# Feed stage: path masks broadcast through DRAM by DMA instead of by matmul, with hidden activations masked in place and three rotating hidden PSUM banks

A Trainium2 kernel in raw Bass, reviewed for correctness before it was run.

## The reference

~~~python
import numpy as np
import jax
import jax.numpy as jnp
def _softmax(x, axis=-1):
    return jax.nn.softmax(x, axis=axis)
def _gelu(x):
    return jax.nn.gelu(x, approximate=True)
def _silu(x):
    return jax.nn.silu(x)
def _sigmoid(x):
    return jax.nn.sigmoid(x)
def _layernorm(x, axis=-1, eps=1e-05):
    m = jnp.mean(x, axis=axis, keepdims=True)
    v = jnp.var(x, axis=axis, keepdims=True)
    return (x - m) / jnp.sqrt(v + eps)
def _scatter_add(tgt, idx, src, axis=0):
    return tgt.at[idx].add(src)
def _segment_sum(src, seg, n):
    return jax.ops.segment_sum(src, seg, n)
kernel_name = 'mk_seq_postln_d1_jaxref_r4_b7ea01'
def setup_inputs(seed: int=0):
    np.random.seed(seed)
    _w = jnp.asarray
    def _L0_attn_setup():
        import jax, jax.numpy as jnp
        import numpy as np
        key = jax.random.key(seed)
        k1, k2, k3 = jax.random.split(key, 3)
        B, S, D, N = (2, 512, 256, 16)
        H = D // N
        x = jax.random.normal(k1, (B, S, D), dtype=jnp.float32)
        W_qkv = jax.random.normal(k2, (N, D, 3 * H), dtype=jnp.float32) / np.sqrt(D).astype(np.float32)
        W_out = jax.random.normal(k3, (N, H, D), dtype=jnp.float32) / np.sqrt(D).astype(np.float32)
        return {'x': x, 'W_qkv': W_qkv, 'W_out': W_out}
    _L0_attn_in = _L0_attn_setup()
    def _L0_ffn_setup():
        import jax, jax.numpy as jnp
        import numpy as np
        B, S, D = (4, 512, 256)
        P = 9
        DM = D // 4
        EPS = 1e-05
        def _mix(x, mix_kernel):
            xp = jnp.pad(x, ((0, 0), (1, 1), (0, 0)))
            return mix_kernel[0] * xp[:, :-2] + mix_kernel[1] * xp[:, 1:-1] + mix_kernel[2] * xp[:, 2:]
        def _layernorm(h, gamma, beta):
            mu = jnp.mean(h, axis=-1, keepdims=True)
            var = jnp.var(h, axis=-1, keepdims=True)
            return (h - mu) * jax.lax.rsqrt(var + EPS) * gamma + beta
        key = jax.random.key(seed)
        ks = jax.random.split(key, 12)
        sc_in = 1.0 / np.sqrt(D)
        sc_mid = 1.0 / np.sqrt(DM)
        return {'x': jax.random.normal(ks[0], (B, S, D), dtype=jnp.float32), 'mix_kernel': jax.random.normal(ks[1], (3, D), dtype=jnp.float32) * 0.5, 'W1': jax.random.normal(ks[2], (P, D, DM), dtype=jnp.float32) * sc_in, 'b1': jnp.zeros((P, DM), dtype=jnp.float32), 'W2': jax.random.normal(ks[3], (P, DM, D), dtype=jnp.float32) * sc_mid, 'b2': jnp.zeros((P, D), dtype=jnp.float32), 'Wo1': jax.random.normal(ks[4], (D, DM), dtype=jnp.float32) * sc_in, 'bo1': jnp.zeros((DM,), dtype=jnp.float32), 'Wo2': jax.random.normal(ks[5], (DM, P), dtype=jnp.float32) * sc_mid, 'bo2': jnp.zeros((P,), dtype=jnp.float32), 'gamma': jnp.ones((D,), dtype=jnp.float32), 'beta': jnp.zeros((D,), dtype=jnp.float32)}
    _L0_ffn_in = _L0_ffn_setup()
    _d = {'L0_attn_x': _L0_attn_in['x'], 'L0_attn_W_qkv': _L0_attn_in['W_qkv'], 'L0_attn_W_out': _L0_attn_in['W_out'], 'L0_ffn_mix_kernel': _L0_ffn_in['mix_kernel'], 'L0_ffn_W1': _L0_ffn_in['W1'], 'L0_ffn_b1': _L0_ffn_in['b1'], 'L0_ffn_W2': _L0_ffn_in['W2'], 'L0_ffn_b2': _L0_ffn_in['b2'], 'L0_ffn_Wo1': _L0_ffn_in['Wo1'], 'L0_ffn_bo1': _L0_ffn_in['bo1'], 'L0_ffn_Wo2': _L0_ffn_in['Wo2'], 'L0_ffn_bo2': _L0_ffn_in['bo2'], 'L0_ffn_gamma': _L0_ffn_in['gamma'], 'L0_ffn_beta': _L0_ffn_in['beta']}
    _x0 = _d['L0_attn_x']
    _d['L0_attn_x'] = jax.random.normal(jax.random.fold_in(jax.random.key(seed), 1), (8, 1024, 256), dtype=_x0.dtype)
    del _x0
    return _d
def reference(L0_attn_x, L0_attn_W_qkv, L0_attn_W_out, L0_ffn_mix_kernel, L0_ffn_W1, L0_ffn_b1, L0_ffn_W2, L0_ffn_b2, L0_ffn_Wo1, L0_ffn_bo1, L0_ffn_Wo2, L0_ffn_bo2, L0_ffn_gamma, L0_ffn_beta):
    def _L0_attn_ref(x, W_qkv, W_out):
        import jax, jax.numpy as jnp
        import numpy as np
        B, S, D = x.shape
        head_dim = W_qkv.shape[-1] // 3
        qkv = jnp.einsum('bsd,ndh->bnsh', x, W_qkv)
        q, k, v = jnp.split(qkv, 3, axis=-1)
        scale = jnp.asarray(1.0 / np.sqrt(head_dim), dtype=x.dtype)
        attn = jnp.einsum('bnqh,bnkh->bnqk', q, k) * scale
        mask = jnp.asarray(-10000000000.0, dtype=x.dtype) * (1.0 - jnp.tril(jnp.ones((S, S), dtype=x.dtype)))
        attn = jax.nn.softmax(attn + mask, axis=-1)
        out = jnp.einsum('bnqk,bnkh->bnqh', attn, v)
        out = out.reshape(B, -1, S)
        return jnp.einsum('bds,nhd->bsd', out, W_out)
    def _L0_ffn_ref(x, mix_kernel, W1, b1, W2, b2, Wo1, bo1, Wo2, bo2, gamma, beta):
        import jax, jax.numpy as jnp
        import numpy as np
        B, S, D = (4, 512, 256)
        P = 9
        DM = D // 4
        EPS = 1e-05
        def _mix(x, mix_kernel):
            xp = jnp.pad(x, ((0, 0), (1, 1), (0, 0)))
            return mix_kernel[0] * xp[:, :-2] + mix_kernel[1] * xp[:, 1:-1] + mix_kernel[2] * xp[:, 2:]
        def _layernorm(h, gamma, beta):
            mu = jnp.mean(h, axis=-1, keepdims=True)
            var = jnp.var(h, axis=-1, keepdims=True)
            return (h - mu) * jax.lax.rsqrt(var + EPS) * gamma + beta
        x_mixed = _mix(x, mix_kernel)
        h = jnp.einsum('bsd,pdm->bspm', x_mixed, W1) + b1
        stacked_paths = jnp.einsum('bspm,pmd->bspd', h, W2) + b2
        scores = jnp.tanh(x_mixed @ Wo1 + bo1) @ Wo2 + bo2
        idx = jnp.argmax(scores, axis=-1)
        weights = jax.nn.one_hot(idx, P, dtype=stacked_paths.dtype)
        collapsed = jnp.einsum('bspd,bsp->bsd', stacked_paths, weights)
        return _layernorm(x + collapsed, gamma, beta)
    x = L0_attn_x
    x = _layernorm(x + _L0_attn_ref(x, L0_attn_W_qkv, L0_attn_W_out), axis=-1)
    x = _layernorm(x + _L0_ffn_ref(x, L0_ffn_mix_kernel, L0_ffn_W1, L0_ffn_b1, L0_ffn_W2, L0_ffn_b2, L0_ffn_Wo1, L0_ffn_bo1, L0_ffn_Wo2, L0_ffn_bo2, L0_ffn_gamma, L0_ffn_beta), axis=-1)
    return x
_drawn_inputs = setup_inputs
def setup_inputs(seed=0):
    import zlib
    import numpy as np
    out = dict(_drawn_inputs(seed))
    spreads = {'L0_ffn_b1': (0.0, 0.1),
     'L0_ffn_b2': (0.0, 0.1),
     'L0_ffn_bo1': (0.0, 0.1),
     'L0_ffn_bo2': (0.0, 0.1),
     'L0_ffn_gamma': (1.0, 0.2),
     'L0_ffn_beta': (0.0, 0.1)}
    factors = {}
    for name, (base, spread) in spreads.items():
        noise = np.random.default_rng([zlib.crc32(name.encode()), seed]).standard_normal(out[name].shape)
        drawn = base * np.exp(spread * noise) if base else spread * noise
        out[name] = jnp.asarray(drawn.astype(out[name].dtype))
    for name, factor in factors.items():
        out[name] = (out[name] * factor).astype(out[name].dtype)
    return out
~~~

## The kernel before

This version passed the check below.

Parts that the change does not touch are left out, as marked.

~~~python
from contextlib import ExitStack
import concourse.bass as bass
from concourse import mybir
ALU = mybir.AluOpType
ACT = mybir.ActivationFunctionType
AX_X = mybir.AxisListType.X
F32 = mybir.dt.float32
BF16 = mybir.dt.bfloat16
P = 128
BATCH, SEQ, D = 8, 1024, 256
HEADS, HD = 16, 16
KC = D // P
TILES = SEQ // P
CHUNK = 512
CHUNKS = SEQ // CHUNK
CT = CHUNK // P
QUAD = 4
QUADS = HEADS // QUAD
SLOTS = BATCH * QUADS
PARTS = 3
TERMS = [(0, 0), (0, 1), (0, 2), (1, 0), (1, 1), (2, 0)]
TROWS = len(TERMS) * HD
MROWS = TROWS + PARTS
SCALE = 0.25
NEG = -4.0e10
LOWEST = -3.0e38
TWO_ONES = 1.0019378662109375
VW = 28
OW = 2 * HD
VBLOCKS = QUAD * VW // HD
VBLOCK = (0, 2, 3, 5)
RUNS = 64
LANES = P // HD
QI = SEQ // RUNS
SENDS = QUAD + 2
PATHS, DM = 9, 64
WEIGHT_DMAS = 16 * (4 + 3 * KC + 2 * ((PATHS + 1) * DM // P - 1) + 5)
PIECE = [(0, 1, 2, 3), (4, 5, 6, 7)]
EPS = 1e-5
UNITS = [((0,), 5), ((1,), 7), ((0, 1, 2, 3), 0), ((3,), 6), ((2,), 7), ((2,), 4), ((3,), 4), ((2,), 5),
         ((0,), 7), ((2,), 6), ((1,), 5), ((3,), 5), ((0,), 4), ((0,), 6), ((0, 1, 2, 3), 1), ((2, 3), 3),
         ((1,), 6), ((0, 1), 3), ((2, 3), 2), ((1,), 4), ((3,), 7), ((0, 1), 2)]
TURN = 2
assert UNITS[TURN][1] == 0
NU = len(UNITS)
RBANKS = 2
LOADS = 16 * (2 * len(TERMS) + 1)
AHEAD = 5
STEPS_IN = 8
def identity(eng, tile, done):
    eng.memset(tile[:, :], 0.0).then_inc(done, 1)
    eng.wait_ge(done, 1)
    eng.affine_select(out=tile[:, :], in_=tile[:, :], compare_op=ALU.not_equal, fill=1.0,
                      base=0, pattern=[[-1, P]], channel_multiplier=1).then_inc(done, 1)
def vblocks(vq):
    return vq[:, :, :, :, :].rearrange("p j t n v -> p j t (n v)")
def v_quads(v_rows, b):
    return v_rows[b].rearrange("t p v -> (t p v)").rearrange("(j p x) -> j p x", j=QUADS, p=P)
def load_piece(sp, quads, qk_parts, v_rows, b, j, first, end):
    qs, ks, vq, loaded = quads
    for d in range(first, end):
# ... lines 62 to 73 left out
class Maxima:
    def __init__(self, nc, ctx, consts, quads):
        def sem(name):
            return ctx.enter_context(nc.semaphore(name))
        self.ident, self.ident16, self.mask16 = consts
        self.qs, self.ks = quads[0], quads[1]
        self.mx = ctx.enter_context(nc.sbuf_tensor("a_mx", [P, 2, QUAD, TILES], F32))
        self.mrow = ctx.enter_context(nc.sbuf_tensor("a_mrow", [QUAD * TILES, PARTS, P], BF16))
        self.mrest = ctx.enter_context(nc.sbuf_tensor("a_mrest", [QUAD * TILES, P], F32))
        self.causal = ctx.enter_context(nc.sbuf_tensor("a_causal", [P, SEQ], F32))
# ... lines 84 to 103 left out
    def span(self, unit, i):
# ... lines 105 to 110 left out
        return [unit.rearrange("p k q -> p (k q)")[:, 0:width]]
    def rows(self, pe, unit, j, i):
        heads, qt = UNITS[i]
        q = slice(qt * P, (qt + 1) * P)
# ... lines 115 to 124 left out
    def make_causal(self, pool):
# ... lines 126 to 128 left out
        pool.affine_select(out=causal[:, SEQ - P:SEQ], in_=causal[:, SEQ - P:SEQ], compare_op=ALU.is_ge,
                           fill=NEG, base=0, pattern=[[-1, P]], channel_multiplier=1).then_inc(self.causal_made, 1)
    def take(self, dve, unit, shown, v, e, i):
        heads, qt = UNITS[i]
# ... lines 133 to 146 left out
    def split(self, dve, ps_x, v):
        mrow, mrest, max_split = self.mrow, self.mrest, self.max_split
        dve.wait_ge(self.max_t, v + 1)
        dve.wait_ge(self.max_sent, 16 * PARTS * v)
        dve.tensor_scalar(mrow[:, 0, :], ps_x, -1.0, None, ALU.mult).then_inc(max_split, 1)
        dve.wait_ge(max_split, 4 * v + 1)
        dve.scalar_tensor_tensor(out=mrest[:, :], in0=ps_x, scalar=-1.0, in1=mrow[:, 0, :],
                                 op0=ALU.mult, op1=ALU.subtract).then_inc(max_split, 1)
        dve.wait_ge(max_split, 4 * v + 2)
        dve.tensor_copy(mrow[:, 1, :], mrest[:, :]).then_inc(max_split, 1)
# ... lines 157 to 164 left out
def project_stage(nc, x, w_qkv, qk_parts, v_rows, residual, maxima, weights, stored, head, inputs,
                  consts, quads):
    with ExitStack() as ctx:
        def sb(name, shape, dt):
            return ctx.enter_context(nc.sbuf_tensor(name, shape, dt))
        def pb(name, shape, dt):
            return ctx.enter_context(nc.psum_tensor(name, shape, dt))
        def sem(name):
            return ctx.enter_context(nc.semaphore(name))
# ... lines 174 to 182 left out
        QKM = 2 * HEADS * HD // P
        HPC = P // HD
# ... lines 185 to 229 left out
        with nc.Block() as block:
            @block.sync
            def _(sp):
# ... lines 233 to 243 left out
                PLAN = {(2, 0): (0, 0, 3), (2, 1): (0, 3, 6), (3, 0): (0, 6, 9), (3, 1): (0, 9, 13),
# ... lines 245 to 267 left out
            def _(pool):
# ... lines 269 to 271 left out
                pool.affine_select(out=mask16[:, :, :], in_=mask16[:, :, :], compare_op=ALU.is_ge, fill=NEG,
                                   base=0, pattern=[[0, QUAD], [-1, P]], channel_multiplier=1).then_inc(const_done, 1)
                pool.wait_ge(ident_done, 2)
                pool.tensor_copy(ident16[:, :], ident[:, :]).then_inc(const_done, 1)
# ... lines 276 to 353 left out
            def _(act):
                def keep_x(b, c, k):
                    act.wait_ge(xt_made, KC * (b * CHUNKS + c) + k + 1)
                    act.activation(x_t[:, c, k, :], ps_t[:, :], ACT.Copy).then_inc(xt_kept, 1)
                    if k == KC - 1 and not (isinstance(b, int) and b == BATCH - 1):
                        load_x(act, b + 1, c)
                def high(u, c, m):
                    act.wait_ge(qk_made, u * QKM + m + 1)
                    act.activation(parts[:, c, m, 0, :], ps_qk[:, m, :], ACT.Copy).then_inc(hi_done, 1)
                def middle(u, c, m):
                    act.wait_ge(rest_done, u * QKM + m + 1)
                    act.activation(parts[:, c, m, 1, :], rest[:, m, :], ACT.Copy).then_inc(mid_done, 1)
                def keep_v(u, c, r):
                    act.wait_ge(v_made, 2 * u + r + 1)
# ... lines 368 to 413 left out
                for qk in range(2):
                    pack(lambda to, of: act.activation(to, of, ACT.Copy), qk, 1).then_inc(w_packed[1], 1)
                act.wait_ge(ones_done, CHUNKS)
                turn(0, False)
# ... lines 418 to 422 left out
            def _(pe):
                pe.wait_ge(ident_done, 2)
                def transposes(b, c, k):
# ... lines 426 to 431 left out
                    ins.then_inc(xt_made, 1)
                def rows(v, i):
                    if not v and not i:
                        pe.wait_ge(loaded[0], LOADS)
# ... lines 436 to 499 left out
                def output_sums():
                    pe.wait_ge(weights_loaded, WEIGHT_DMAS)
                    pe.wait_ge(sum_ones, 1)
                    WC = HEADS * HD // P
# ... lines 504 to 513 left out
class Residual:
    def __init__(self, nc, ctx, inputs, x, heads_out):
        def sb(name, shape):
            return ctx.enter_context(nc.sbuf_tensor(name, shape, F32))
        def sem(name):
            return ctx.enter_context(nc.semaphore(name))
        self.x_in, self.a_in, _ = inputs
        self.x, self.heads_out = x, heads_out
        self.sums_rows = nc.dram_tensor("sums_rows", (BATCH, HEADS, SEQ), F32).ap()
        self.part_rows = nc.dram_tensor("part_rows", (HEADS, SEQ), F32).ap()
        self.aw_rows = nc.dram_tensor("aw_rows", (BATCH, SEQ, D), F32).ap()
# ... lines 525 to 578 left out
    def spread_inv(self, sp, b):
# ... lines 580 to 585 left out
        for r in range(LANES):
            sp.dma_start(self.inv_in[r * HD:(r + 1) * HD, :, :, :].rearrange("h n t i -> h n (t i)"),
                         spread[r].broadcast_to((HD, HEADS, P))).then_inc(self.inv_loaded, 16)
    def add_tiles(self, pool, b, tiles):
        pool.wait_ge(self.in_loaded, 16 * (LANES + 1) * (b + 1))
# ... lines 591 to 608 left out
class Head:
    def __init__(self, nc, ctx):
        def sb(name, shape):
            return ctx.enter_context(nc.sbuf_tensor(name, shape, F32))
        def sem(name):
            return ctx.enter_context(nc.semaphore(name))
# ... lines 615 to 648 left out
    def scale(self, pool):
# ... lines 650 to 652 left out
        pool.wait_ge(self.rs_done, 1)
        pool.tensor_tensor(self.nb_a[:, :], self.nm_a[:, :], self.rs_a[:, :], ALU.mult).then_inc(self.nb_done, 1)
    def normalize(self, dve):
        dve.wait_ge(self.aw_loaded[0], 16)
# ... lines 657 to 677 left out
    def mix(self, dve, banks, mixk):
# ... lines 679 to 683 left out
        for k in range(KC):
# ... lines 685 to 688 left out
            dve.scalar_tensor_tensor(out=self.mixa[:, k, :], in0=self.x1_t[:, k, 1:SEQ + 1],
                                     scalar=mixk[:, 1, k:k + 1], in1=self.mixa[:, k, :],
                                     op0=ALU.mult, op1=ALU.add).then_inc(self.chain, 1)
            dve.wait_ge(self.chain, 3 + k)
            dve.scalar_tensor_tensor(out=self.xm[:, k, :], in0=self.x1_t[:, k, 2:SEQ + 2],
                                     scalar=mixk[:, 2, k:k + 1], in1=self.mixa[:, k, :],
                                     op0=ALU.mult, op1=ALU.add).then_inc(self.xm_done, 1)
def attend_stage(nc, qk_parts, v_rows, residual, maxima, head, mixk, stored, consts, quads):
    with ExitStack() as ctx:
        def sb(name, shape, dt):
            return ctx.enter_context(nc.sbuf_tensor(name, shape, dt))
        def pb(name, shape, dt):
            return ctx.enter_context(nc.psum_tensor(name, shape, dt))
        def sem(name):
            return ctx.enter_context(nc.semaphore(name))
# ... lines 704 to 706 left out
        STEPS = [(0, 0), (0, 3), (0, 1), (0, 2), (1, 1), (1, 0), (1, 5), (1, 4), (1, 7), (1, 3), (1, 6), (1, 2)]
        NST = len(STEPS)
        GROUPS = [(0,), (1,), (2,), (3,), (4, 5), (6, 7), (8, 9), (10, 11)]
        UNIT_AT = [0, 2.5, 4, 7.5, 8, 11.5, 13, 16, 18.5, 20, 22.5, 24.5, 26.5, 28, 30.5, 33, 35.5, 38.5, 40, 42.5, 44, 47]
        OUT_AT = [5, 10, 14, 21, 25, 33, 41, 47]
        KEEP_AT = (29, 6)
        PB = 4
        BANKS = 3
# ... lines 715 to 731 left out
        with nc.Block() as block:
# ... lines 733 to 854 left out
            def _(pe):
                def rows(v, j, i):
                    pe.wait_ge(maxima.rows_max, NU * v + i - 1)
                    if i == TURN + 2:
# ... lines 859 to 923 left out
def feed_stage(nc, residual, head, weights, w_loaded, out):
    with ExitStack() as ctx:
        def sb(name, shape, dt):
            return ctx.enter_context(nc.sbuf_tensor(name, shape, dt))
        def pb(name, shape, dt):
            return ctx.enter_context(nc.psum_tensor(name, shape, dt))
        def sem(name):
            return ctx.enter_context(nc.semaphore(name))
        w1_sb, w2_sb, wo2_sb, bias, mixk, row = weights
        PATHS, DM = w1_sb.shape[2] - 1, w1_sb.shape[3]
        MC = w2_sb.shape[1]
        LAST = MC - 1
        X2 = DM + PATHS
        ones = sb("f_ones", [P, P], F32)
        gb = sb("f_gb", [P, 2, D], F32)
        bo2_sb = sb("f_bo2", [P, PATHS], F32)
        prio = sb("f_prio", [P, PATHS], F32)
        ident = sb("f_ident", [P, P], F32)
        ident16 = sb("f_ident16", [P, P], BF16)
        widen = sb("f_widen", [P, PATHS + 1, DM], BF16)
        aw = [sb(f"f_aw{e}", [P, TILES, D], F32)[:, :, :] for e in range(2)]
        x1 = [head.x1, sb("f_x1", [P, TILES, D], F32)[:, :, :]]
        xm = [head.xm, sb("f_xm", [P, KC, SEQ], F32)[:, :, :]]
        x1_t, mixa, half = head.x1_t, head.mixa, head.half
        st_a, mv_a, ve_a, rs_a, nm_a, nb_a = head.st_a, head.mv_a, head.ve_a, head.rs_a, head.nm_a, head.nb_a
        hid = sb("f_hid", [P, MC, CHUNK], F32)
        hm = sb("f_hm", [P, 2, MC, CHUNK], F32)
        sc = sb("f_sc", [P, CT, PATHS], F32)
        eq = sb("f_eq", [P, CT, PATHS], F32)
        best = sb("f_best", [P, 2, CT], F32)
        pick = sb("f_pick", [P, CT, PATHS], BF16)
        pick_t = sb("f_pick_t", [P, CHUNK], BF16)
        y = sb("f_y", [P, CT, D], F32)
        z = sb("f_z", [P, CT, D], F32)
        xb = sb("f_xb", [P, CT, D], F32)
        st_b = sb("f_st_b", [P, CT, 6], F32)
        mv_b = sb("f_mv_b", [P, CT, 2], F32)
        ve_b = sb("f_ve_b", [P, CT], F32)
        rs_b = sb("f_rs_b", [P, 2, CT], F32)
        nm_b = sb("f_nm_b", [P, CT], F32)
        nb_b = sb("f_nb_b", [P, CT], F32)
        res = sb("f_res", [P, 2, CT, D], F32)
        ps_t = pb("f_ps_t", [P, 2, CHUNK], F32)
        ps_h = pb("f_ps_h", [P, 2, CHUNK], F32)
        ps_k = pb("f_ps_k", [P, CHUNK], F32)
        ps_o = pb("f_ps_o", [P, 2, 2, D], F32)
        ps_c = pb("f_ps_c", [P, CHUNK], F32)
        ps_pick = ps_c[:, CHUNK // 2:CHUNK].bitcast(BF16)
        mask_banks = [ps_h[:, 0, :], ps_h[:, 1, :], ps_k[:, :], ps_h[:, 1, :], ps_k[:, :]]
        const_done = sem("f_const_done")
        pool_const = sem("f_pool_const")
        ones_done = sem("f_ones_done")
        bcast_made = sem("f_bcast_made")
        bcast_kept = sem("f_bcast_kept")
        aw_loaded = head.aw_loaded
# ... lines 979 to 988 left out
        h_made = sem("f_h_made")
        h_kept = sem("f_h_kept")
        sc_made = sem("f_sc_made")
        picked = sem("f_picked")
        pick_made = sem("f_pick_made")
        pick_kept = sem("f_pick_kept")
        k_made = sem("f_k_made")
        hm_done = sem("f_hm_done")
        o_made = sem("f_o_made")
        y_done = sem("f_y_done")
        xb_done = sem("f_xb_done")
        carrier = sem("f_carrier")
        res_done = sem("f_res_done")
        stored = sem("f_stored")
        def norms(b, c, last):
            return 5 * b - (0 if c and not last else 1 if c else 3)
        TAIL = 1 + 5 * (BATCH - 1)
        def turns(eng, turn, *between):
            for e in range(2):
# ... lines 1008 to 1015 left out
        with nc.Block() as block:
# ... lines 1017 to 1045 left out
                    store(BATCH - 1, c)
                sp.wait_ge(stored, 16 * CHUNKS * BATCH)
            @block.gpsimd
            def _(pool):
                pool.memset(ones[:, :], 1.0).then_inc(ones_done, 1)
                identity(pool, ident, const_done)
                pool.memset(widen[:, :, :], 0.0).then_inc(pool_const, 1)
                pool.memset(pick_t[:, :], 0.0).then_inc(pool_const, 1)
                for p in range(PATHS):
                    pool.memset(prio[:, p:p + 1], float(PATHS - p)).then_inc(pool_const, 1)
                pool.wait_ge(const_done, 2)
                pool.tensor_copy(ident16[:, :], ident[:, :]).then_inc(pool_const, 1)
                pool.wait_ge(pool_const, 3 + PATHS)
                pool.affine_select(out=widen[:, :, :], in_=widen[:, :, :], compare_op=ALU.not_equal, fill=1.0,
                                   base=0, pattern=[[-1, PATHS + 1], [0, DM]], channel_multiplier=1)\
                    .then_inc(pool_const, 1)
                def rsqrt(count, ve, rs, k):
                    pool.wait_ge(ve_done, count)
                    pool.tensor_tensor(rs, ve, half[:, 0:k], ALU.pow).then_inc(rs_done, 1)
                def scale_a(before):
                    rsqrt(before + 1, ve_a[:, :], rs_a[:, :], TILES)
                    pool.wait_ge(rs_done, before + 1)
                    pool.tensor_tensor(nb_a[:, :], nm_a[:, :], rs_a[:, :], ALU.mult).then_inc(nb_done, 1)
                def add_beta(n, e, c):
                    pool.wait_ge(x1_done, n + 1)
                    pool.tensor_tensor(xb[:, :, :], x1[e][:, c * CT:(c + 1) * CT, :],
                                       gb[:, 1, :].rearrange("p (o d) -> p o d", o=1).broadcast_to((P, CT, D)),
                                       ALU.add).then_inc(xb_done, 1)
                def finish(base):
                    for i in range(2):
                        rsqrt(base + i + 1, ve_b[:, :], rs_b[:, i, :], CT)
                    pool.wait_ge(rs_done, base + 2)
                    pool.tensor_tensor(nb_b[:, :], nm_b[:, :], rs_b[:, 1, :], ALU.mult).then_inc(nbb_done, 1)
                def turn(b, e, last):
                    first = isinstance(b, int) and b == 0
# ... lines 1081 to 1102 left out
            def _(act):
                for i in range(2):
                    act.wait_ge(bcast_made, i + 1)
                    act.activation(gb[:, i, :], ps_t[:, i, 0:D], ACT.Copy).then_inc(bcast_kept, 1)
                act.wait_ge(bcast_made, 3)
                act.activation(bo2_sb[:, :], ps_c[:, 0:PATHS], ACT.Copy).then_inc(bcast_kept, 1)
                act.wait_ge(w_loaded, WEIGHT_DMAS)
                def normalize(b, e, g):
# ... lines 1111 to 1119 left out
                def keep_transposed(b, g):
                    act.wait_ge(xm_done, KC * b)
                    for k in range(KC):
                        act.wait_ge(xt_made, 4 * b + 2 * g + k + 1)
                        act.activation(x1_t[:, k, 1 + g * CHUNK:1 + (g + 1) * CHUNK], ps_t[:, k, :],
                                       ACT.Copy).then_inc(xt_kept, 1)
                def mix_first(b, k):
                    act.wait_ge(xt_kept, 4 * b + KC + k + 1)
                    act.activation(mixa[:, k, :], x1_t[:, k, 0:SEQ], ACT.Copy,
                                   scale=mixk[:, 0, k:k + 1]).then_inc(mix0_done, 1)
                def end(n, c):
                    act.wait_ge(nbb_done, n + 1)
                    if not (isinstance(n, int) and n == 0):
                        act.wait_ge(stored, 16 * n)
                    for i in range(CT):
                        ins = act.activation(res[:, c, i, :], z[:, i, :], ACT.Identity, scale=rs_b[:, 1, i:i + 1],
                                             bias=nb_b[:, i:i + 1])
                    ins.then_inc(res_done, 1)
                def turn(b, e, last):
                    for c in range(CHUNKS):
                        n = CHUNKS * b + c
                        ahead = c == 1 and not last
                        def keep_hidden(m):
                            act.wait_ge(h_made, MC * n + m + 2)
                            act.activation(hid[:, m, :], ps_h[:, (m + 1) % 2, :], ACT.Identity,
                                           bias=bias[:, m:m + 1]).then_inc(h_kept, 1)
                        act.wait_ge(hm_done, MC * n)
                        act.wait_ge(h_made, MC * n + 1)
                        act.activation(hid[DM:P, LAST, :], ps_h[DM:P, 0, :], ACT.Tanh,
                                       bias=bias[DM:P, LAST:MC]).then_inc(h_kept, 1)
                        act.activation(hid[0:DM, LAST, :], ps_h[0:DM, 0, :], ACT.Identity,
                                       bias=bias[0:DM, LAST:MC]).then_inc(h_kept, 1)
                        keep_hidden(0)
                        if ahead:
                            normalize(b + 1, 1 - e, 1)
                            keep_transposed(b + 1, 0)
                        keep_hidden(1)
                        keep_hidden(2)
                        if ahead:
                            keep_transposed(b + 1, 1)
                            mix_first(b + 1, 0)
                        keep_hidden(3)
                        if ahead:
                            mix_first(b + 1, 1)
                        act.wait_ge(pick_made, n + 1)
                        act.activation(pick_t[0:PATHS, :], ps_pick[0:PATHS, :], ACT.Copy).then_inc(pick_kept, 1)
                        if not (isinstance(n, int) and n < 2):
                            act.wait_ge(o_made, 2 * (n - 1))
                        act.activation(hm[DM:X2, c, LAST, :], ps_pick[0:PATHS, :], ACT.Copy).then_inc(pick_kept, 1)
                        if not (isinstance(b, int) and b == 0):
                            end(n - 2, c)
                        if c == 0 and not last:
                            normalize(b + 1, 1 - e, 0)
                turns(act, turn)
                for c in range(CHUNKS):
                    end(CHUNKS * (BATCH - 1) + c, c)
            @block.vector
            def _(dve):
                dve.wait_ge(w_loaded, WEIGHT_DMAS)
                links = [0]
                def link(ins, turn):
                    base, total = turn
                    links[0] += 1
                    ins.then_inc(chain, 1)
                    dve.wait_ge(chain, base + links[0])
                def statistics(src, tiles, st, mv, ve, at, nm=None):
                    for i in range(tiles):
# ... lines 1187 to 1199 left out
                def mix(b, e, k, at):
# ... lines 1201 to 1204 left out
                    dve.scalar_tensor_tensor(out=xm[e][:, k, :], in0=x1_t[:, k, 2:SEQ + 2],
                                             scalar=mixk[:, 2, k:k + 1], in1=mixa[:, k, :],
                                             op0=ALU.mult, op1=ALU.add).then_inc(xm_done, 1)
                def choose(n, at):
                    dve.wait_ge(sc_made, n + 1)
                    link(dve.tensor_tensor(sc[:, :, :],
                                           ps_c[:, 0:CT * PATHS].rearrange("p (t q) -> p t q", q=PATHS),
# ... lines 1212 to 1217 left out
                    link(dve.tensor_tensor(sc[:, :, :], eq[:, :, :],
                                           prio[:, :].rearrange("p (o q) -> p o q", o=1).broadcast_to((P, CT, PATHS)),
                                           ALU.mult), at)
                    link(dve.tensor_reduce(best[:, 1, :], sc[:, :, :], AX_X, ALU.max), at)
                    dve.tensor_tensor(pick[:, :, :], sc[:, :, :],
                                      best[:, 1, :].rearrange("p (t o) -> p t o", o=1).broadcast_to((P, CT, PATHS)),
                                      ALU.is_equal).then_inc(picked, 1)
                def keep_hidden(n, c, i):
                    rows = P if i < LAST else DM
                    dve.wait_ge(k_made, MC * n + i + 1)
                    dve.wait_ge(h_kept, (MC + 1) * (n + 1))
                    dve.tensor_tensor(hm[0:rows, c, i, :], mask_banks[i][0:rows, :], hid[0:rows, i, :], ALU.mult)\
                       .then_inc(hm_done, 1)
                def add_x1(n, e, c, r):
                    dve.wait_ge(o_made, 2 * n + r + 1)
                    dve.tensor_tensor(y[:, 2 * r:2 * r + 2, :], ps_o[:, r, :, :],
                                      x1[e][:, c * CT + 2 * r:c * CT + 2 * r + 2, :], ALU.add)\
                       .then_inc(y_done, 1)
                def finish(n, base, at):
                    dve.wait_ge(y_done, 2 * n + 2)
                    if not (isinstance(n, int) and n == 0):
# ... lines 1239 to 1244 left out
                    link(ins, at)
                def finish_rest(n, base, at):
                    dve.wait_ge(rs_done, base + 1)
                    dve.wait_ge(xb_done, n + 1)
                    for i in range(CT):
# ... lines 1250 to 1254 left out
                def turn(b, e, last):
                    first = isinstance(b, int) and b == 0
                    at = (A0 + (0 if first else TOTAL * b - 2 * FINISH), None)
                    links[0] = 0
                    for c in range(CHUNKS):
                        n = CHUNKS * b + c
                        if not first:
                            finish(n - 2, norms(b, c, last), at)
                        choose(n, at)
                        if not first:
                            finish_rest(n - 2, norms(b, c, last), at)
                        if c == 0 and not last:
                            layernorm(1 - e, 8 * (b + e) + 16, at)
                        if c == 1 and not last:
                            for k in range(KC):
                                mix(b + 1, 1 - e, k, at)
                        if c or not first:
                            add_x1(n - 1, *((e, 0) if c else (1 - e, 1)), 0)
                        for i in range(MC):
                            keep_hidden(n, c, i)
                        if c or not first:
                            add_x1(n - 1, *((e, 0) if c else (1 - e, 1)), 1)
                    assert links[0] == TOTAL - (2 * FINISH if first else 2 + KC if last else 0), links
                def after_first():
                    residual.invert(dve, BATCH - 1)
                FINISH = 2 + 2 + 2
                A0, TOTAL = 2 + KC, 2 * 5 + 2 + KC + 2 * FINISH
                dve.wait_ge(bcast_kept, 3)
                turns(dve, turn, after_first, lambda: None)
                at = (A0 + TOTAL * BATCH - 2 * FINISH - 2 - KC, None)
                links[0] = 0
                n = CHUNKS * (BATCH - 1)
                finish(n, TAIL, at)
                finish_rest(n, TAIL, at)
                for r in range(2):
                    add_x1(n + 1, 1, 1, r)
                finish(n + 1, TAIL + 2, at)
                finish_rest(n + 1, TAIL + 2, at)
            @block.tensor
            def _(pe):
                pe.wait_ge(w_loaded, WEIGHT_DMAS)
                pe.wait_ge(ones_done, 1)
                for i in range(2):
                    pe.matmul(ps_t[:, i, 0:D], ones[0:1, :], row[:, i * D:(i + 1) * D], start=True, stop=True)\
                      .then_inc(bcast_made, 1)
                pe.matmul(ps_c[:, 0:PATHS], ones[0:1, :], row[:, 2 * D:2 * D + PATHS], start=True, stop=True)\
                  .then_inc(bcast_made, 1)
                def transposes(b, e, g, k):
# ... lines 1303 to 1307 left out
                    ins.then_inc(xt_made, 1)
                def output(n, c, t):
                    if t % 2 == 0:
                        pe.wait_ge(y_done, 2 * n)
                    for m in range(MC):
                        rows = P if m < LAST else X2
                        ins = pe.matmul(ps_o[:, t // 2, t % 2, :], hm[0:rows, c, m, t * P:(t + 1) * P],
                                        w2_sb[0:rows, m, :], start=(m == 0), stop=(m == LAST))
                    if t % 2:
                        ins.then_inc(o_made, 1)
                def turn(b, e, last):
                    pe.wait_ge(xm_done, KC * (b + 1))
                    for c in range(CHUNKS):
                        n = CHUNKS * b + c
                        before = not (isinstance(n, int) and n == 0)
                        def hidden(i):
                            m = LAST if i == 0 else i - 1
                            if i >= 2:
                                pe.wait_ge(h_kept, (MC + 1) * n + i)
                            if i < 2 and before:
                                pe.wait_ge(hm_done, MC * (n - 1) + (1, 4)[i])
                            for k in range(KC):
                                ins = pe.matmul(ps_h[:, i % 2, :],
                                                w1_sb[:, k, 2 * m:2 * m + 2, :].rearrange("d p m -> d (p m)"),
                                                xm[e][:, k, c * CHUNK:(c + 1) * CHUNK],
                                                start=(k == 0), stop=(k == KC - 1))
                            ins.then_inc(h_made, 1)
                        hidden(0)
                        hidden(1)
                        if not before:
                            pe.wait_ge(bcast_kept, 3)
                            pe.wait_ge(pool_const, 4 + PATHS)
                        pe.wait_ge(h_kept, (MC + 1) * n + 1)
                        for t in range(CT):
                            ins = pe.matmul(ps_c[:, t * PATHS:(t + 1) * PATHS], hid[DM:P, LAST, t * P:(t + 1) * P],
                                            wo2_sb[DM:P, :], start=True, stop=True)
                        ins.then_inc(sc_made, 1)
                        for i in range(2, MC):
                            if c == 1 and not last and i in (2, 4):
                                for k in range(KC):
                                    transposes(b + 1, 1 - e, i // 2 - 1, k)
                            hidden(i)
                        if before:
                            pe.wait_ge(pick_kept, 2 * n)
                            output(n - 1, 1 - c, 0)
                        pe.wait_ge(picked, n + 1)
                        for t in range(CT):
                            ins = pe.transpose(ps_pick[0:PATHS, t * P:(t + 1) * P], pick[:, t, :], ident16[:, :])
                        ins.then_inc(pick_made, 1)
                        if before:
                            output(n - 1, 1 - c, 1)
                        pe.wait_ge(pick_kept, 2 * n + 1)
                        pe.wait_ge(h_kept, (MC + 1) * (n + 1))
                        for i in range(MC):
                            if i >= 3:
                                pe.wait_ge(hm_done, MC * n + i - 1)
                            pe.matmul(mask_banks[i], widen[:, 2 * i:2 * i + 2, :].rearrange("p q m -> p (q m)"),
                                      pick_t[:, :], start=True, stop=True).then_inc(k_made, 1)
                            if i in (2, 4) and before:
                                output(n - 1, 1 - c, 1 + i // 2)
                turns(pe, turn)
                pe.wait_ge(hm_done, MC * CHUNKS * BATCH)
                pe.wait_ge(pick_kept, 2 * CHUNKS * BATCH)
                for t in range(CT):
                    output(CHUNKS * BATCH - 1, 1, t)
HANDED = {}
def project(nc, x, w_qkv, qk_parts, v_rows, consts, quads):
# ... lines 1375 to 1380 left out
def feed(nc, division, inputs, load_in, weights, w_loaded, out):
# ... lines 1382 to 1384 left out
    with ExitStack() as ctx:
        residual = Residual(nc, ctx, inputs, x, division.heads_out)
        head = Head(nc, ctx)
        with ExitStack() as inner:
            def sb(name, shape, dt):
                return inner.enter_context(nc.sbuf_tensor(name, shape, dt))
# ... lines 1391 to 1396 left out
            loaded = [inner.enter_context(nc.semaphore(f"s_loaded{j}")) for j in range(QUADS)]
            consts, quads = (ident, ident16, mask16), (qs, ks, vq, loaded)
            stored = [[inner.enter_context(nc.semaphore(f"s_{n}_stored{c}")) for c in range(CHUNKS)]
# ... lines 1400 to 1405 left out
_INS = ['L0_attn_x', 'L0_attn_W_qkv', 'L0_attn_W_out', 'L0_ffn_mix_kernel', 'L0_ffn_W1', 'L0_ffn_b1',
        'L0_ffn_W2', 'L0_ffn_b2', 'L0_ffn_Wo1', 'L0_ffn_bo1', 'L0_ffn_Wo2', 'L0_ffn_bo2',
        'L0_ffn_gamma', 'L0_ffn_beta']
def layer(nc, x, w_qkv, w_out, mix_kernel, w1, b1, w2, b2, wo1, bo1, wo2, bo2, gamma, beta, out):
    qk_parts = nc.dram_tensor("qk_parts", (BATCH, 2 * HEADS * HD, PARTS, SEQ), BF16).ap()
    v_rows = nc.dram_tensor("v_rows", (BATCH, TILES, P, HEADS * VW), F32).ap()
    inv_rows = nc.dram_tensor("inv_rows", (QUAD, SEQ), F32).ap()
    heads_out = nc.dram_tensor("heads_out", (BATCH, SEQ, D), F32).ap()
    PATHS, _, DM = w1.shape
    MC = (PATHS + 1) * DM // P
    LAST = MC - 1
    X2 = DM + PATHS
    with ExitStack() as ctx:
        def sb(name, shape, dt, stack=ctx):
            return stack.enter_context(nc.sbuf_tensor(name, shape, dt))
# ... lines 1421 to 1429 left out
        w_loaded = ctx.enter_context(nc.semaphore("f_w_loaded"))
        in_loaded = ctx.enter_context(nc.semaphore("f_in_loaded"))
# ... lines 1432 to 1434 left out
        def load_weights(sp):
# ... lines 1436 to 1440 left out
            for k in range(KC):
                rows = slice(k * P, (k + 1) * P)
                sp.dma_start(w1_sb[:, k, 0:PATHS, :], w1[:, rows, :].rearrange("p d m -> d p m"))\
                    .then_inc(w_loaded, 16)
                sp.dma_start(w1_sb[:, k, PATHS, :], wo1[rows, :]).then_inc(w_loaded, 16)
                sp.dma_start(mixk[:, :, k], mix_kernel[:, rows].rearrange("t d -> d t"),
                             allow_slow_non_contiguous=True).then_inc(w_loaded, 16)
            for m in range(LAST):
                sp.dma_start(w2_sb[:, m, :], w2[2 * m:2 * m + 2].rearrange("q m d -> (q m) d"))\
                    .then_inc(w_loaded, 16)
                sp.dma_start(bias[:, m:m + 1],
                             b1[2 * m:2 * m + 2].rearrange("q (m o) -> (q m) o", o=1)).then_inc(w_loaded, 16)
            sp.dma_start(w2_sb[0:DM, LAST, :], w2[PATHS - 1]).then_inc(w_loaded, 16)
            sp.dma_start(w2_sb[DM:X2, LAST, :], b2).then_inc(w_loaded, 16)
            sp.dma_start(bias[0:DM, LAST:MC], b1[PATHS - 1].rearrange("(m o) -> m o", o=1)).then_inc(w_loaded, 16)
            sp.dma_start(bias[DM:P, LAST:MC], bo1.rearrange("(m o) -> m o", o=1)).then_inc(w_loaded, 16)
            sp.dma_start(wo2_sb[DM:P, :], wo2).then_inc(w_loaded, 16)
        division = Division(nc, ctx, inv_rows, heads_out)
        with ExitStack() as inner:
# ... lines 1460 to 1465 left out
            loaded = [inner.enter_context(nc.semaphore(f"a_loaded{j}")) for j in range(QUADS)]
# ... lines 1467 to 1470 left out
def kernel(**inputs):
# ... lines 1472 to 1477 left out
    for name in _INS:
        a = _np.ascontiguousarray(inputs[name])
        arrays[f"in_{name}_dram"] = a
        args.append(nc.dram_tensor(f"in_{name}_dram", a.shape, _mybir.dt.from_np(a.dtype), kind="ExternalInput").ap())
    out = nc.dram_tensor("out_0_dram", (BATCH, SEQ, D), F32, kind="ExternalOutput").ap()
# ... lines 1483 to 1486 left out
~~~

## The change

The feed stage used to widen each chunk's one-hot path choice to the 64 rows of every path with five matmuls, and DVE multiplied a separate `hid` buffer by those PSUM masks into `hm`. The new version stores the transposed choice to a small DRAM tensor and reloads it into `pmask` with two broadcasting DMAs on the ACT queue. ACT writes hidden rows straight into the double-buffered `hm`, and DVE masks them in place one chunk later to hide the DMA latency. This frees tensor-engine time and a PSUM bank, which becomes a third hidden bank.

~~~diff
--- before.py
+++ after.py
@@ -933,27 +933,30 @@
         PATHS, DM = w1_sb.shape[2] - 1, w1_sb.shape[3]
         MC = w2_sb.shape[1]
         LAST = MC - 1
         X2 = DM + PATHS
+        HB = 3
+        MASK_DMAS = 16 * 2
         ones = sb("f_ones", [P, P], F32)
         gb = sb("f_gb", [P, 2, D], F32)
         bo2_sb = sb("f_bo2", [P, PATHS], F32)
         prio = sb("f_prio", [P, PATHS], F32)
         ident = sb("f_ident", [P, P], F32)
         ident16 = sb("f_ident16", [P, P], BF16)
-        widen = sb("f_widen", [P, PATHS + 1, DM], BF16)
         aw = [sb(f"f_aw{e}", [P, TILES, D], F32)[:, :, :] for e in range(2)]
         x1 = [head.x1, sb("f_x1", [P, TILES, D], F32)[:, :, :]]
         xm = [head.xm, sb("f_xm", [P, KC, SEQ], F32)[:, :, :]]
         x1_t, mixa, half = head.x1_t, head.mixa, head.half
         st_a, mv_a, ve_a, rs_a, nm_a, nb_a = head.st_a, head.mv_a, head.ve_a, head.rs_a, head.nm_a, head.nb_a
-        hid = sb("f_hid", [P, MC, CHUNK], F32)
+        opt = sb("f_opt", [P, CHUNK], F32)
+        pmask = sb("f_pmask", [P, MC, CHUNK], BF16)
         hm = sb("f_hm", [P, 2, MC, CHUNK], F32)
         sc = sb("f_sc", [P, CT, PATHS], F32)
         eq = sb("f_eq", [P, CT, PATHS], F32)
         best = sb("f_best", [P, 2, CT], F32)
         pick = sb("f_pick", [P, CT, PATHS], BF16)
-        pick_t = sb("f_pick_t", [P, CHUNK], BF16)
+        pick_t = sb("f_pick_t", [PATHS, CHUNK], BF16)
+        pick_rows = nc.dram_tensor("pick_rows", (PATHS, CHUNK), BF16).ap()
         y = sb("f_y", [P, CT, D], F32)
         z = sb("f_z", [P, CT, D], F32)
         xb = sb("f_xb", [P, CT, D], F32)
         st_b = sb("f_st_b", [P, CT, 6], F32)
@@ -963,14 +966,12 @@
         nm_b = sb("f_nm_b", [P, CT], F32)
         nb_b = sb("f_nb_b", [P, CT], F32)
         res = sb("f_res", [P, 2, CT, D], F32)
         ps_t = pb("f_ps_t", [P, 2, CHUNK], F32)
-        ps_h = pb("f_ps_h", [P, 2, CHUNK], F32)
-        ps_k = pb("f_ps_k", [P, CHUNK], F32)
+        ps_h = pb("f_ps_h", [P, HB, CHUNK], F32)
         ps_o = pb("f_ps_o", [P, 2, 2, D], F32)
         ps_c = pb("f_ps_c", [P, CHUNK], F32)
         ps_pick = ps_c[:, CHUNK // 2:CHUNK].bitcast(BF16)
-        mask_banks = [ps_h[:, 0, :], ps_h[:, 1, :], ps_k[:, :], ps_h[:, 1, :], ps_k[:, :]]
         const_done = sem("f_const_done")
         pool_const = sem("f_pool_const")
         ones_done = sem("f_ones_done")
         bcast_made = sem("f_bcast_made")
@@ -991,14 +992,16 @@
         sc_made = sem("f_sc_made")
         picked = sem("f_picked")
         pick_made = sem("f_pick_made")
         pick_kept = sem("f_pick_kept")
-        k_made = sem("f_k_made")
+        pick_stored = sem("f_pick_stored")
+        mask_loaded = sem("f_mask_loaded")
         hm_done = sem("f_hm_done")
         o_made = sem("f_o_made")
         y_done = sem("f_y_done")
         xb_done = sem("f_xb_done")
         carrier = sem("f_carrier")
+        act_turn = sem("f_act_turn")
         res_done = sem("f_res_done")
         stored = sem("f_stored")
         def norms(b, c, last):
             return 5 * b - (0 if c and not last else 1 if c else 3)
@@ -1048,18 +1051,12 @@
             @block.gpsimd
             def _(pool):
                 pool.memset(ones[:, :], 1.0).then_inc(ones_done, 1)
                 identity(pool, ident, const_done)
-                pool.memset(widen[:, :, :], 0.0).then_inc(pool_const, 1)
-                pool.memset(pick_t[:, :], 0.0).then_inc(pool_const, 1)
                 for p in range(PATHS):
                     pool.memset(prio[:, p:p + 1], float(PATHS - p)).then_inc(pool_const, 1)
                 pool.wait_ge(const_done, 2)
                 pool.tensor_copy(ident16[:, :], ident[:, :]).then_inc(pool_const, 1)
-                pool.wait_ge(pool_const, 3 + PATHS)
-                pool.affine_select(out=widen[:, :, :], in_=widen[:, :, :], compare_op=ALU.not_equal, fill=1.0,
-                                   base=0, pattern=[[-1, PATHS + 1], [0, DM]], channel_multiplier=1)\
-                    .then_inc(pool_const, 1)
                 def rsqrt(count, ve, rs, k):
                     pool.wait_ge(ve_done, count)
                     pool.tensor_tensor(rs, ve, half[:, 0:k], ALU.pow).then_inc(rs_done, 1)
                 def scale_a(before):
@@ -1134,21 +1131,33 @@
                     for i in range(CT):
                         ins = act.activation(res[:, c, i, :], z[:, i, :], ACT.Identity, scale=rs_b[:, 1, i:i + 1],
                                              bias=nb_b[:, i:i + 1])
                     ins.then_inc(res_done, 1)
+                def load_masks(n):
+                    act.wait_ge(pick_stored, 16 * (n + 1))
+                    if not (isinstance(n, int) and n == 0):
+                        act.wait_ge(hm_done, MC * n)
+                    act.sem_inc(act_turn, 1)
+                    for d in range(2):
+                        paths = pick_rows[d:PATHS:2, :].rearrange("m (o s) -> o m s", o=1)
+                        act.dma_start(pmask[d * DM:(d + 1) * DM, 0:MC - d, :],
+                                      paths.broadcast_to((DM, MC - d, CHUNK))).then_inc(mask_loaded, 16)
                 def turn(b, e, last):
                     for c in range(CHUNKS):
                         n = CHUNKS * b + c
                         ahead = c == 1 and not last
                         def keep_hidden(m):
                             act.wait_ge(h_made, MC * n + m + 2)
-                            act.activation(hid[:, m, :], ps_h[:, (m + 1) % 2, :], ACT.Identity,
+                            act.activation(hm[:, c, m, :], ps_h[:, (m + 1) % HB, :], ACT.Identity,
                                            bias=bias[:, m:m + 1]).then_inc(h_kept, 1)
-                        act.wait_ge(hm_done, MC * n)
+                        if not (isinstance(n, int) and n == 0):
+                            act.wait_ge(sc_made, n)
+                        if not (isinstance(n, int) and n < 2):
+                            act.wait_ge(o_made, 2 * (n - 1))
                         act.wait_ge(h_made, MC * n + 1)
-                        act.activation(hid[DM:P, LAST, :], ps_h[DM:P, 0, :], ACT.Tanh,
+                        act.activation(opt[DM:P, :], ps_h[DM:P, 0, :], ACT.Tanh,
                                        bias=bias[DM:P, LAST:MC]).then_inc(h_kept, 1)
-                        act.activation(hid[0:DM, LAST, :], ps_h[0:DM, 0, :], ACT.Identity,
+                        act.activation(hm[0:DM, c, LAST, :], ps_h[0:DM, 0, :], ACT.Identity,
                                        bias=bias[0:DM, LAST:MC]).then_inc(h_kept, 1)
                         keep_hidden(0)
                         if ahead:
                             normalize(b + 1, 1 - e, 1)
@@ -1161,12 +1170,18 @@
                         keep_hidden(3)
                         if ahead:
                             mix_first(b + 1, 1)
                         act.wait_ge(pick_made, n + 1)
-                        act.activation(pick_t[0:PATHS, :], ps_pick[0:PATHS, :], ACT.Copy).then_inc(pick_kept, 1)
-                        if not (isinstance(n, int) and n < 2):
-                            act.wait_ge(o_made, 2 * (n - 1))
+                        if not (isinstance(n, int) and n == 0):
+                            act.wait_ge(pick_stored, 16 * n)
+                        act.activation(pick_t[:, :], ps_pick[0:PATHS, :], ACT.Copy).then_inc(pick_kept, 1)
+                        act.wait_ge(pick_kept, 2 * n + 1)
+                        if not (isinstance(n, int) and n == 0):
+                            act.wait_ge(mask_loaded, MASK_DMAS * n)
+                        act.sem_inc(act_turn, 1)
+                        act.dma_start(pick_rows, pick_t[:, :]).then_inc(pick_stored, 16)
                         act.activation(hm[DM:X2, c, LAST, :], ps_pick[0:PATHS, :], ACT.Copy).then_inc(pick_kept, 1)
+                        load_masks(n)
                         if not (isinstance(b, int) and b == 0):
                             end(n - 2, c)
                         if c == 0 and not last:
                             normalize(b + 1, 1 - e, 0)
@@ -1223,11 +1238,11 @@
                                       best[:, 1, :].rearrange("p (t o) -> p t o", o=1).broadcast_to((P, CT, PATHS)),
                                       ALU.is_equal).then_inc(picked, 1)
                 def keep_hidden(n, c, i):
                     rows = P if i < LAST else DM
-                    dve.wait_ge(k_made, MC * n + i + 1)
+                    dve.wait_ge(mask_loaded, MASK_DMAS * (n + 1))
                     dve.wait_ge(h_kept, (MC + 1) * (n + 1))
-                    dve.tensor_tensor(hm[0:rows, c, i, :], mask_banks[i][0:rows, :], hid[0:rows, i, :], ALU.mult)\
+                    dve.tensor_tensor(hm[0:rows, c, i, :], hm[0:rows, c, i, :], pmask[0:rows, i, :], ALU.mult)\
                        .then_inc(hm_done, 1)
                 def add_x1(n, e, c, r):
                     dve.wait_ge(o_made, 2 * n + r + 1)
                     dve.tensor_tensor(y[:, 2 * r:2 * r + 2, :], ps_o[:, r, :, :],
@@ -1260,8 +1275,11 @@
                         n = CHUNKS * b + c
                         if not first:
                             finish(n - 2, norms(b, c, last), at)
                         choose(n, at)
+                        if c or not first:
+                            for i in range(MC):
+                                keep_hidden(n - 1, 1 - c, i)
                         if not first:
                             finish_rest(n - 2, norms(b, c, last), at)
                         if c == 0 and not last:
                             layernorm(1 - e, 8 * (b + e) + 16, at)
@@ -1269,10 +1287,8 @@
                             for k in range(KC):
                                 mix(b + 1, 1 - e, k, at)
                         if c or not first:
                             add_x1(n - 1, *((e, 0) if c else (1 - e, 1)), 0)
-                        for i in range(MC):
-                            keep_hidden(n, c, i)
                         if c or not first:
                             add_x1(n - 1, *((e, 0) if c else (1 - e, 1)), 1)
                     assert links[0] == TOTAL - (2 * FINISH if first else 2 + KC if last else 0), links
                 def after_first():
@@ -1284,8 +1300,10 @@
                 at = (A0 + TOTAL * BATCH - 2 * FINISH - 2 - KC, None)
                 links[0] = 0
                 n = CHUNKS * (BATCH - 1)
                 finish(n, TAIL, at)
+                for i in range(MC):
+                    keep_hidden(n + 1, 1, i)
                 finish_rest(n, TAIL, at)
                 for r in range(2):
                     add_x1(n + 1, 1, 1, r)
                 finish(n + 1, TAIL + 2, at)
@@ -1321,26 +1339,26 @@
                         n = CHUNKS * b + c
                         before = not (isinstance(n, int) and n == 0)
                         def hidden(i):
                             m = LAST if i == 0 else i - 1
-                            if i >= 2:
-                                pe.wait_ge(h_kept, (MC + 1) * n + i)
-                            if i < 2 and before:
-                                pe.wait_ge(hm_done, MC * (n - 1) + (1, 4)[i])
+                            if i >= HB:
+                                pe.wait_ge(h_kept, (MC + 1) * n + i - HB + 2)
+                            elif before:
+                                pe.wait_ge(h_kept, (MC + 1) * n - (1, 0, 2)[i])
                             for k in range(KC):
-                                ins = pe.matmul(ps_h[:, i % 2, :],
+                                ins = pe.matmul(ps_h[:, i % HB, :],
                                                 w1_sb[:, k, 2 * m:2 * m + 2, :].rearrange("d p m -> d (p m)"),
                                                 xm[e][:, k, c * CHUNK:(c + 1) * CHUNK],
                                                 start=(k == 0), stop=(k == KC - 1))
                             ins.then_inc(h_made, 1)
                         hidden(0)
                         hidden(1)
                         if not before:
                             pe.wait_ge(bcast_kept, 3)
-                            pe.wait_ge(pool_const, 4 + PATHS)
+                            pe.wait_ge(pool_const, 1 + PATHS)
                         pe.wait_ge(h_kept, (MC + 1) * n + 1)
                         for t in range(CT):
-                            ins = pe.matmul(ps_c[:, t * PATHS:(t + 1) * PATHS], hid[DM:P, LAST, t * P:(t + 1) * P],
+                            ins = pe.matmul(ps_c[:, t * PATHS:(t + 1) * PATHS], opt[DM:P, t * P:(t + 1) * P],
                                             wo2_sb[DM:P, :], start=True, stop=True)
                         ins.then_inc(sc_made, 1)
                         for i in range(2, MC):
                             if c == 1 and not last and i in (2, 4):
@@ -1348,24 +1366,17 @@
                                     transposes(b + 1, 1 - e, i // 2 - 1, k)
                             hidden(i)
                         if before:
                             pe.wait_ge(pick_kept, 2 * n)
+                            pe.wait_ge(hm_done, MC * n)
                             output(n - 1, 1 - c, 0)
                         pe.wait_ge(picked, n + 1)
                         for t in range(CT):
                             ins = pe.transpose(ps_pick[0:PATHS, t * P:(t + 1) * P], pick[:, t, :], ident16[:, :])
                         ins.then_inc(pick_made, 1)
                         if before:
-                            output(n - 1, 1 - c, 1)
-                        pe.wait_ge(pick_kept, 2 * n + 1)
-                        pe.wait_ge(h_kept, (MC + 1) * (n + 1))
-                        for i in range(MC):
-                            if i >= 3:
-                                pe.wait_ge(hm_done, MC * n + i - 1)
-                            pe.matmul(mask_banks[i], widen[:, 2 * i:2 * i + 2, :].rearrange("p q m -> p (q m)"),
-                                      pick_t[:, :], start=True, stop=True).then_inc(k_made, 1)
-                            if i in (2, 4) and before:
-                                output(n - 1, 1 - c, 1 + i // 2)
+                            for t in range(1, CT):
+                                output(n - 1, 1 - c, t)
                 turns(pe, turn)
                 pe.wait_ge(hm_done, MC * CHUNKS * BATCH)
                 pe.wait_ge(pick_kept, 2 * CHUNKS * BATCH)
                 for t in range(CT):
~~~

## The check

The check is the build for the chip, then a run in the instruction-level simulator with its race detector on. The run must end, and the outputs must be finite and agree with the reference within bounds. The ways it can end:

A. it passes
B. a data race: two accesses to the same memory (SBUF, PSUM or DRAM) that nothing orders, a PSUM bank conflict among them
C. a semaphore race: a wait that different increments can meet, or an increment or clear that is not ordered with a wait and can change what the wait sees
D. deadlock or hang: instructions wait on each other for ever, whether the build finds the cycle, the simulator stops, or the run times out
E. NaN or inf turns up in an output or on the way
F. wrong values: finite, but they differ from the reference by more than the check allows
G. a read of memory that was never written or still holds another tile's data, or an access out of bounds
H. the build refuses the kernel: no space, an operand or instruction that the hardware rules do not allow, or a check of the builder such as low-precision accumulation
I. the chip stops the program with an error

## The review, before the run

Constants are MC=5, LAST=4, HB=3, CT=4, with 16 chunks numbered n=0..15.

**Hidden banks.** ACT raises `h_kept` six times per chunk: tanh, LAST, then m=0..3.
- Within a chunk, `i - HB + 2` gives 6n+2 for i=3, so both bank 0 readers are done. It gives 6n+3 for i=4, so bank 1's reader is done.
- Across chunks, `(1, 0, 2)[i]` gives 6n-1, 6n and 6n-2. These are the last readers of banks 0, 1 and 2 in chunk n-1 (m=2, m=3, m=1). All three match.
- `ps_h` with three banks, `ps_t` 2, `ps_o` 2 and `ps_c` 1 total eight.

**`hm`, now written by ACT, then DVE, then read by PE.**
- ACT(n) waits `o_made` ≥ 2(n-1), so all of output(n-2), the last reader of `hm[c]`, is finished.
- DVE waits `h_kept` ≥ 6(n+1) for the chunk it masks.
- PE waits `hm_done` ≥ 5n and `pick_kept` ≥ 2n before output(n-1).
- DVE writes only rows 0:64 of LAST while ACT writes rows 64:73, so those are disjoint.

**`opt`.** ACT waits `sc_made` ≥ n before overwriting. PE waits `h_kept` ≥ 6n+1 before reading. Only rows 64:128 are written and read.

**`pick_t`, `pick_rows`, `pmask`.**
- `pick_t` is rewritten after `pick_stored` ≥ 16n.
- The store waits on its producer with `act.wait_ge(pick_kept, 2 * n + 1)`, and on the previous readers of `pick_rows` with `mask_loaded` ≥ 32n.
- The reload waits `pick_stored` ≥ 16(n+1), and `hm_done` ≥ 5n for the last readers of `pmask`.
- The two mask DMAs share a semaphore, but every wait is on the full 32 per chunk. The next pair cannot start earlier, so no partial sum can satisfy a wait.

**`ps_c`.** ACT reads `ps_pick` of chunk n while PE will next write scores of n+1 in the same bank. PE waits `h_kept` ≥ 6(n+1)+1. That tanh follows both copies on ACT's in-order queue, and the old version used the same edge.

**Deadlock.**
- DVE(n) runs choose(n), then masks n-1, which needs ACT(n-1)'s `load_masks`. That needs `hm_done` 5(n-1), supplied by DVE(n-1).
- PE(n) raises `sc_made` before it waits `hm_done` 5n, so DVE can reach that masking.
- ACT's `pick_made` wait needs PE's output(n-1, t=0), hence the same DVE masks. It does not need ACT's own later work.
- In the c=1 turn, hidden(3) precedes the second group of transposes, matching ACT's keep order.
- The tail masks chunk 15 after `mask_loaded` 512. ACT(15) gets there with `hm_done` 75 from DVE(15). The total reaches 80, as PE's final wait asks.

**`pool_const`.** Nine `prio` memsets plus the `ident16` copy give 10 = 1 + PATHS. DVE's use of `prio` is covered through `sc_made`. `links` is not touched by masking, so the assert holds.

**Layout.** `pick_rows[d:PATHS:2]` yields paths 0,2,4,6,8 for the lower half and 1,3,5,7 for the upper. That is MC-d rows each, matching `w1_sb[:, k, 2*m:2*m+2]`. `pmask[64:128, LAST]` is never loaded, and never read because `rows` is DM there.

**Numerics and space.** The mask is exactly 0 or 1 in bf16, so the f32 product is unchanged. Both DVE inputs start at partition 0. SBUF use falls: `widen` (1280 B) and `hid` (10240 B) go, `opt` (2048 B) and `pmask` (5120 B) arrive.

**Least trust.** The DMA path issued from ACT: the stepped DRAM slice under `broadcast_to`, and `act.sem_inc(act_turn, 1)` ahead of the store and ahead of the two mask DMAs. `act_turn` is never waited on, so it cannot race. The stage already has a `carrier` semaphore whose uses are not shown. The omitted bodies of `normalize`, `finish` and the pool turn could hide an edge that relied on the removed PE waits. However, the old order placed `add_x1(..., 1)` after masking, so its overwrite guard could not have come from `hm_done` and must come from another edge, likely an explicit one.

A 85%, B 4%, C 1%, D 3%, E 0.5%, F 1.5%, G 1%, H 3.5%, I 0.5%

Forecast: A

## The result

The version passed the check. It also gave the right result on a Trainium2 chip.

## Why

The change removes the mask matmuls and the `hid` buffer, so every guard on the hidden activations had to be re-derived. The lines shown below do that. The check and the chip run are both of the whole version; every "would have" here is worked from the code and was not run.

**`hm` is now written by ACT, masked by DVE and read by PE.** ACT writes half `c` in chunk n after `act.wait_ge(o_made, 2 * (n - 1))`. `o_made` rises twice per chunk of output, so this covers output(n-2), the last reader of that half. The wait used to stand just before the `ps_pick` copy into `hm`. Moved up, it names the edge directly. `act.wait_ge(h_made, MC * n + 1)` gives the same edge, because PE issues the first hidden matmuls of chunk n after output(n-2) and matmuls complete in program order. DVE masks only after `dve.wait_ge(h_kept, (MC + 1) * (n + 1))`, and PE reads after the added `pe.wait_ge(hm_done, MC * n)`. Without that added wait, PE could have summed unmasked paths.

**The three hidden banks.** ACT raises `h_kept` six times per chunk, in the order tanh, LAST, m=0, 1, 2, 3.
- Inside a chunk, `i - HB + 2` gives 6n+2 and 6n+3. These are the last earlier readers of banks 0 and 1.
- Across chunks, `(1, 0, 2)[i]` gives 6n-1, 6n and 6n-2. These are m=2 on bank 0, m=3 on bank 1 and m=1 on bank 2.
- Exchanging the 2 with either other entry would have let a matmul start on a bank ACT was still reading. Exchanging the first two would have been safe, since `hidden(0)` would then wait for all six.

**The mask's trip through DRAM.** The store follows `act.wait_ge(pick_kept, 2 * n + 1)`, so `pick_t` is complete. The reload follows `act.wait_ge(pick_stored, 16 * (n + 1))`. That wait is essential, because the DMA page of the Trainium skill says two DMAs on one queue are not ordered and only the full completion count proves the data landed. In the other direction, `mask_loaded` ≥ 32n protects `pick_rows`, `hm_done` ≥ 5n protects `pmask`, and `pick_stored` ≥ 16n protects `pick_t`. Both mask DMAs share one semaphore, but DVE waits for all 32 of the chunk, and the next pair cannot start before DVE has used this one.

**No cycle.** In PE order, chunk n raises `sc_made` first, then waits for `hm_done` ≥ 5n, then does output(n-1). In DVE order, chunk n does `choose(n, at)`, then masks n-1. That masking needs `mask_loaded` ≥ 32n and `h_kept` ≥ 6n, both from ACT's work in chunk n-1. ACT's `load_masks(n)` comes last of these and needs its own store and those finished masks. The counts go by chunk, not by turn: had DVE still masked chunk n inside turn n, ACT's `hm_done` count would be the same, but DVE would have waited there for the round trip. At the end, the tail masks chunk 15, which brings `hm_done` to 80, the count PE's final wait asks for.

**Values and space.** The mask is exactly 0 or 1, so bf16 loses nothing. Paths 0, 2, 4, 6, 8 go to the lower half and 1, 3, 5, 7 to the upper. The unloaded `pmask[64:128, LAST]` is never read, since `rows` is DM there. PSUM stays at eight banks, and SBUF falls by 4352 bytes per partition.

**Not settled.** The body of `normalize`, part of `mix` and most of the pool turn are left out above. That their own guards suffice rests on the clean detector run, not on lines shown. The purpose of `act_turn` is not shown either; nothing shown waits on it.

## On a chip

A clean simulator run does not by itself show that the DRAM round trip holds under real DMA timing, where completions on one queue are not ordered; this rests on the DMA page of the Trainium skill. Here the chip also gave the right result, though how many runs were made is not shown.

## The review in hindsight

The forecast of A was right. Two steps decided it. One was counting six `h_kept` increments per chunk against `(1, 0, 2)[i]` and `i - HB + 2`. The other was walking the new chunk offset: "PE(n) raises `sc_made` before it waits `hm_done` 5n, so DVE can reach that masking."

One real gap is in the closing doubt. It speaks of an edge "that relied on the removed PE waits", but the change also removed ACT's `act.wait_ge(hm_done, MC * n)` at the top of the chunk and DVE's wait on `k_made`. The `add_x1` argument deals with the first for DVE's reads of `x1`: an explicit guard for the r=1 read also covers the r=0 read, which DVE makes earlier. The second was not followed. DVE's `mix` overwrites `xm[1-e]`, which PE read in the previous turn. What still orders that is `dve.wait_ge(sc_made, n + 1)` in `choose`, which PE raises after those reads.

The least-trusted place, the DMA path from ACT, held.

## What to carry to other kernels

When a temporary buffer is removed and its consumer moves one trip later, list every wait that went with it and name the line that now gives each edge, including edges those waits gave by accident. Count the reader of each rotating bank in the order the engine really raises its semaphore, not in index order. For a round trip through DRAM, look at least for a wait for the producer before the store, the store's full completion count before the reload, the reload's full completion count before its reader, and guards in the reverse direction on each buffer.
